# A change to a kernel

A Trainium2 kernel in raw Bass. Each change is traced through the code before it is run; then its result is given, and at the end why.

## The inputs

From the reference program:

~~~python
kernel_name = 'mk_adaln_ffn_d2_seqx_r8_5d6784'
~~~

The reference program's inputs, by name, type and shape:

~~~text
x: float32 [128, 32, 512]
cond_128: float32 [128, 128]
fside_S_0: float32 [32]
L0_cond_W0: float32 [128, 128]
L0_cond_b0: float32 [128]
L0_cond_W1: float32 [128, 128]
L0_cond_b1: float32 [128]
L0_cond_W2: float32 [128, 8]
L0_cond_b2: float32 [8]
L0_cond_weight: float32 [8, 32, 32, 1]
L0_cond_bias_k: float32 [8, 32]
L0_ffn_W_up: float32 [512, 512]
L0_ffn_gate_w: float32 [4, 512]
L0_ffn_expert_bias: float32 [4]
L0_ffn_lora_A: float32 [4, 8, 512]
L0_ffn_lora_B: float32 [4, 512, 8]
L1_cond_weight: float32 [32, 8, 9]
L1_cond_c_weight: float32 [32, 128]
L1_ffn_W_base: float32 [512, 512]
L1_ffn_b_base: float32 [512]
L1_ffn_W_gate: float32 [8, 512]
L1_ffn_A: float32 [8, 16, 512]
L1_ffn_B: float32 [8, 512, 16]
~~~

## The kernel

This version passes the check below. Parts that the changes do not touch are left out, as marked.

~~~python
from contextlib import ExitStack
import concourse.bass as bass
from concourse import mybir
ALU = mybir.AluOpType
ACT = mybir.ActivationFunctionType
AX_X = mybir.AxisListType.X
F32 = mybir.dt.float32
F32R = mybir.dt.float32r
U32 = mybir.dt.uint32
P = 128
B = 128
C = 32
H = 512
SPT = P // C
NT = B // SPT
NQ = 4
NM = H // NQ
KC = H // P
E0, R0 = 4, 8
Z0 = E0 * R0
E1, R1 = 8, 16
KATT = 8
TAPS = 9
GROUPS = 4
GC = C // GROUPS
SLOTS = TAPS + NQ - 1
PAD = NM + 2
HALF = H // 2
L0W = H + Z0 + E0
L1W = HALF + P + E1
XQ = 16 * SPT
EARLY = 4 * P
REST = 3
LOWEST = -3.4028234663852886e38
def adaln_ffn(nc, x, cond, fside, W0, b0, W1, b1, W2, b2, wmix, bias_k, w_up, gate_w,
# ... lines 36 to 38 left out
    rows_dram = nc.dram_tensor("agg_rows", [B * C], F32, kind="Internal").ap()
    with ExitStack() as ctx:
        def sb(name, shape, dt=F32):
            return ctx.enter_context(nc.sbuf_tensor(name, shape, dt))
        def sem(name):
            return ctx.enter_context(nc.semaphore(name))
        def bank(name, banks=1):
            return ctx.enter_context(nc.psum_tensor(name, [P, banks, 512], F32))
        ps_mix, ps_conv, ps_turn, ps_ct = (bank(n) for n in ("ps_mix", "ps_conv", "ps_turn", "ps_ct"))
        ps_up, ps_base = bank("ps_up", 2), bank("ps_base", 2)
# ... lines 49 to 54 left out
        wup_raw, wbase_raw = sb("wup_raw", [P, NQ, H]), sb("wbase_raw", [P, KC, H])
        ga_raw, a1_raw, g1_raw = sb("ga_raw", [Z0 + E0, H]), sb("a1_raw", [P, H]), sb("g1_raw", [E1, H])
        lb_raw, b1m_raw = sb("lb_raw", [P, E0, NQ, R0]), sb("b1m_raw", [P, E1, NQ, R1])
        ident = sb("ident", [P, P])
# ... lines 59 to 70 left out
        biasT = sb("biasT", [P, B])
        att_b = sb("att_b", [P, NT, KATT])
        wmix_t = sb("wmix_t", [P, C, KATT])
        rows = sb("rows", [P, B * C])
        up_hi, up_lo = sb("up_hi", [P, KC, L0W], F32R), sb("up_lo", [P, KC, L0W], F32R)
        base_hi = sb("base_hi", [P, NQ, 2, L1W], F32R)
        base_lo = sb("base_lo", [P, NQ, 2, L1W], F32R)
        lb_w, lb_tmp = sb("lb_w", [3 * Z0, H], F32R), sb("lb_tmp", [3 * Z0, H], F32R)
        b1_hi, b1_lo = sb("b1_hi", [P, H], F32R), sb("b1_lo", [P, H], F32R)
        taps = sb("taps", [C, GROUPS, GC, TAPS + 2 * (NQ - 1)])
        taps_q = sb("taps_q", [C, SLOTS, C, NQ])
        conv_hi, conv_lo = sb("conv_hi", [P, SLOTS, C], F32R), sb("conv_lo", [P, SLOTS, C], F32R)
        wmix_rep = sb("wmix_rep", [C, KATT, SPT, C])
        lane_rep = sb("lane_rep", [P, SPT, C])
        lb_rep = sb("lb_rep", [P, NQ, 3, E0, R0])
        b1m_t = sb("b1m_t", [P, NQ, E1, R1])
# ... lines 87 to 92 left out
        zT = sb("zT", [3 * Z0, P], F32R)
        x1p = sb("x1p", [P, NQ, NM])
        x1b = sb("x1b", [P, 2, H])
        xq = sb("xq", [P, SPT, PAD])
        xq_hi, xq_lo = sb("xq_hi", [P, SPT, PAD], F32R), sb("xq_lo", [P, SPT, PAD], F32R)
        c32, c_hi, c_lo = sb("c32", [P, SPT, NM]), sb("c_hi", [P, NQ, P], F32R), sb("c_lo", [P, NQ, P], F32R)
# ... lines 99 to 101 left out
        hw = sb("hw", [P, E1, R1])
        hT_hi, hT_lo = sb("hT_hi", [P, P], F32R), sb("hT_lo", [P, P], F32R)
        ot = sb("ot", [P, 2, H])
        in_cond, in_mlp = sem("in_cond"), [sem(f"in_mlp{n}") for n in range(3)]
        in_mix, in_bias, in_ctx, in_conv = sem("in_mix"), sem("in_bias"), sem("in_ctx"), sem("in_conv")
        in_rows, in_b1 = sem("in_rows"), sem("in_b1")
        in_up, in_base = [sem("in_up0"), sem("in_up1")], sem("in_base")
        in_small0, in_a1, in_fside, in_gate = sem("in_small0"), sem("in_a1"), sem("in_fside"), sem("in_gate")
        x_in = [sem("x_in0"), sem("x_in1")]
        rows_out, rows_in = sem("rows_out"), [sem("rows_in0"), sem("rows_in_rest")]
        xq_in, stored = sem("xq_in"), [sem("stored0"), sem("stored1")]
        ident_zero, ident_ready, consts_ready = sem("ident_zero"), sem("ident_ready"), sem("consts_ready")
        wctx_turned, wctx_copied, table_loaded = sem("wctx_turned"), sem("wctx_copied"), sem("table_loaded")
# ... lines 115 to 121 left out
        aggb_ready, ctx_ready, attb_ready = sem("aggb_ready"), sem("ctx_ready"), sem("attb_ready")
        wmix_turned, wmix_ready, conv_turned, conv_ready = (sem("wmix_turned"), sem("wmix_ready"),
                                                            sem("conv_turned"), sem("conv_ready"))
        convhi_ready = sem("convhi_ready")
        wmix_copied, lane_copied, lb_copied, b1_copied = (sem("wmix_copied"), sem("lane_copied"),
                                                          sem("lb_copied"), sem("b1_copied"))
        fill_done, fill_hi, fill_lo = sem("fill_done"), sem("fill_hi"), sem("fill_lo")
        prod_done, gsum_done, mixw_done = sem("prod_done"), sem("gsum_done"), sem("mixw_done")
        mix_done, y32_done, yhi_done, ylo_done = sem("mix_done"), sem("y32_done"), sem("yhi_done"), sem("ylo_done")
        up_done, gate0_step, z_ready, zt_done, zT_ready = (sem("up_done"), sem("gate0_step"), sem("z_ready"),
                                                           sem("zt_done"), sem("zT_ready"))
        upgate_done, basegate_done = sem("upgate_done"), sem("basegate_done")
        lb_done, x1_done, x1b_done = sem("lb_done"), sem("x1_done"), sem("x1b_done")
        xqhi_done, xqlo_done, ct_done = sem("xqhi_done"), sem("xqlo_done"), sem("ct_done")
        conv_done, c32_done, chi_done, clo_done = sem("conv_done"), sem("c32_done"), sem("chi_done"), sem("clo_done")
        base_done, gate1_step, m81_ready, e2_ready, hw_done = (sem("base_done"), sem("gate1_step"), sem("m81_ready"),
                                                               sem("e2_ready"), sem("hw_done"))
        zhi_done, slots_ready = sem("zhi_done"), sem("slots_ready")
        ht_done, hthi_done, htlo_done = sem("ht_done"), sem("hthi_done"), sem("htlo_done")
        delta_done, out_done = sem("delta_done"), sem("out_done")
        fills = []
# ... lines 143 to 145 left out
                          up_hi[:, :, cols], up_lo[:, :, cols]))
        ga = [ga_raw[:, k * P:(k + 1) * P] for k in range(KC)]
        fills.append(((in_small0, 48), ga, KC, Z0 + E0, up_hi[:, :, H:L0W], up_lo[:, :, H:L0W]))
        LB_FILL = len(fills)
        fills.append(((lb_copied, 1), [lb_rep[:, q].rearrange("m a e r -> m (a e r)")
                                        for q in range(NQ)], NQ, NM, None, None))
        fills.append(((in_gate, 16), [g1_raw[:, q:H:NQ] for q in range(NQ)], NQ, E1,
                      base_hi[:, :, 0, HALF + P:L1W], base_lo[:, :, 0, HALF + P:L1W]))
        for q in range(NQ):
            fills.append(((in_base, 32), [wbase_raw[:, dc, q:H:NQ] for dc in range(KC)], KC, P,
                          base_hi[:, q, :, 0:HALF].rearrange("m j (k d) -> m j k d", k=2),
                          base_lo[:, q, :, 0:HALF].rearrange("m j (k d) -> m j k d", k=2)))
        fills.append(((in_a1, 16), [a1_raw[:, q:H:NQ] for q in range(NQ)], NQ, P,
                      base_hi[:, :, 0, HALF:HALF + P], base_lo[:, :, 0, HALF:HALF + P]))
        fills.append(((b1_copied, 1), [b1m_t[:, q].rearrange("m e r -> m (e r)") for q in range(NQ)], NQ, NM,
                      b1_hi[:].rearrange("p (m q) -> p q m", q=NQ), b1_lo[:].rearrange("p (m q) -> p q m", q=NQ)))
        NF = len(fills)
        NF0 = LB_FILL + 1
        NF1, NF2 = NF0 + 1, NF0 + 1 + NQ
        bank_of = [ps_up[:, 0], ps_up[:, 1], ps_base[:, 0], ps_base[:, 1], ps_ct[:, 0], ps_turn[:, 0],
                   ps_mix[:, 0, SLOTS * C:], ps_base[:, 0], ps_base[:, 1], ps_ct[:, 0], ps_conv[:, 0],
                   ps_base[:, 0], ps_base[:, 1]]
        bank_free = [None, None, None, None, (wmix_ready, 1), None,
                     (y32_done, 1), (fill_lo, 3), (fill_lo, 4), (fill_lo, 5), (ctx_ready, 1),
                     (fill_lo, 8), (fill_lo, 9)]
        assert len(bank_of) == len(bank_free) == NF
        def fill_bank(n, parts=P):
            _, _, cnt, width, hi, _ = fills[n]
            v = bank_of[n][0:parts, 0:cnt * width].rearrange("p (k d) -> p k d", k=cnt)
            if hi is not None and len(hi.shape) == 4:
                v = v.rearrange("p (j k) d -> p j k d", j=2)
            return v
        def once(tile):
            return not isinstance(tile, int) or 0 <= tile < NT
        def after(eng, sem, count):
            if not isinstance(count, int) or count > 0:
                eng.wait_ge(sem, count)
        FIRST, LAST = 4, NT - 2
        STEPS = NT + 2
        def iterate(eng, body):
            for i in range(FIRST):
                body(i, i % 2)
            with eng.Fori(FIRST // 2, LAST // 2) as pair:
                body(pair * 2, 0)
                body(pair * 2 + 1, 1)
            for i in range(LAST, STEPS):
                body(i, i % 2)
        def pair_count(i, par, off):
            return (i + (off - (par + off) % 2)) * 8 + 16
        def position_major(c):
            return c[:].rearrange("m p (b o) -> m b p o", b=SPT)
        block = ctx.enter_context(nc.Block())
        @block.sync
        def _(sp):
            def load_x(t, par):
                sp.dma_start(xt[:, par], x_rows[bass.ds(t * P, P), :]).then_inc(x_in[par], 16)
            def load_base(half):
                k2 = slice(half * KC // 2, (half + 1) * KC // 2)
                sp.dma_start(wbase_raw[:, k2], w_base.rearrange("(k p) h -> p k h", p=P)[:, k2])\
                    .then_inc(in_base, 16)
            sp.dma_start(cond_s[:], cond).then_inc(in_cond, 16)
            sp.dma_start(W0_s[:], W0).then_inc(in_mlp[0], 16)
            sp.dma_start(b0_s[:], b0.rearrange("(p a) -> p a", a=1)).then_inc(in_mlp[0], 16)
            sp.dma_start(W1_s[:], W1).then_inc(in_mlp[1], 16)
            sp.dma_start(b1_s[:], b1.rearrange("(p a) -> p a", a=1)).then_inc(in_mlp[1], 16)
            sp.dma_start(W2_s[:], W2).then_inc(in_mlp[2], 16)
            sp.dma_start(b2_s[:], b2.partition_broadcast(P)).then_inc(in_mlp[2], 16)
            sp.dma_start(biask_s[:], bias_k).then_inc(in_bias, 16)
            sp.dma_start(wmix_s[:], wmix.rearrange("k o i a -> o k (i a)")).then_inc(in_mix, 16)
            for half in range(2):
                q2 = slice(half * NQ // 2, (half + 1) * NQ // 2)
                sp.dma_start(wup_raw[:, q2], w_up.rearrange("(m q) h -> m q h", q=NQ)[:, q2])\
                    .then_inc(in_up[half], 16)
                if half == 0:
                    load_x(0, 0)
# ... lines 221 to 230 left out
            for q in range(NQ):
                sp.dma_start(fside_s[q * C:(q + 1) * C], fside.rearrange("(o a) -> o a", a=1))\
                    .then_inc(in_fside, 16)
            sp.dma_start(a1_raw[:], a1.rearrange("e r d -> (e r) d")).then_inc(in_a1, 16)
            sp.dma_start(bbase_s[:], b_base.partition_broadcast(P)).then_inc(in_rows, 16)
            def body(i, par):
                if once(i):
                    sp.wait_ge(x1_done, i + 1)
                    after(sp, xqlo_done, i)
                    for b in range(SPT):
                        sp.dma_start(xq[:, b, 1:1 + NM], x1p[b * C:(b + 1) * C]).then_inc(xq_in, 16)
                    if not isinstance(i, int) or i + 2 < NT:
                        load_x(i + 2, par)
                if isinstance(i, int) and i < REST:
                    part = (B * C - EARLY) // REST
                    cols = slice(EARLY + i * part, B * C if i == REST - 1 else EARLY + (i + 1) * part)
                    sp.dma_start(rows[:, cols], rows_dram[cols].partition_broadcast(P)).then_inc(rows_in[1], 16)
                if once(i - 2):
                    sp.wait_ge(out_done, i - 1)
                    sp.dma_start(out_rows[bass.ds((i - 2) * P, P), :], ot[:, par]).then_inc(stored[par], 16)
            iterate(sp, body)
            for par in range(2):
                sp.wait_ge(stored[par], 16 * (NT // 2))
        @block.gpsimd
        def _(pool):
            pool.memset(ident[:], 0.0).then_inc(ident_zero, 1)
            pool.wait_ge(ident_zero, 1)
            pool.affine_select(out=ident[:], in_=ident[:], compare_op=ALU.not_equal, fill=1.0, base=0,
                               pattern=[[-1, P]], channel_multiplier=1).then_inc(ident_ready, 1)
            pool.dma_start(ga_raw[0:Z0], lora_a.rearrange("e r h -> (e r) h")).then_inc(in_small0, 16)
            pool.dma_start(ga_raw[Z0:Z0 + E0], gate_w).then_inc(in_small0, 16)
            pool.dma_start(lb_raw[:].rearrange("m e q r -> m e (q r)"),
                           lora_b.rearrange("e (m q) r -> m e (q r)", q=NQ)).then_inc(in_small0, 16)
# ... lines 264 to 269 left out
            def make_prod(t):
                after(pool, gsum_done, t * 2)
                pool.tensor_tensor(prod[:], wmix_t[:], att_b[:, bass.ds(t, 1), :].to_broadcast([P, C, KATT]),
                                   ALU.mult).then_inc(prod_done, 1)
# ... lines 274 to 277 left out
            pool.wait_ge(attb_ready, 1)
            pool.wait_ge(wmix_ready, 1)
            make_prod(0)
            make_prod(1)
            pool.dma_start(b1m_raw[:].rearrange("m e q r -> m e (q r)"),
                           bb1.rearrange("e (m q) r -> m e (q r)", q=NQ)).then_inc(in_b1, 16)
            pool.wait_ge(y32_done, 1)
            pool.wait_ge(yhi_done, 1)
            pool.tensor_tensor(y_lo[:], y32[:], y_hi[:], ALU.subtract).then_inc(ylo_done, 1)
            pool.wait_ge(in_b1, 16)
            pool.tensor_copy(b1m_t[:], b1m_raw[:].rearrange("m e q r -> m q e r")).then_inc(b1_copied, 1)
            def body(i, par):
                if once(i - 1):
                    pool.wait_ge(xqhi_done, i)
                    pool.wait_ge(xq_in, i * XQ)
                    pool.tensor_tensor(xq_lo[:], xq[:], xq_hi[:], ALU.subtract).then_inc(xqlo_done, 1)
                if once(i + 2):
                    make_prod(i + 2)
                if once(i + 1):
                    pool.wait_ge(y32_done, i + 2)
                    pool.wait_ge(yhi_done, i + 2)
                    pool.tensor_tensor(y_lo[:], y32[:], y_hi[:], ALU.subtract).then_inc(ylo_done, 1)
                if isinstance(i, int) and i == 0:
                    pool.wait_ge(in_rows, 32)
                if once(i):
                    pool.wait_ge(x1_done, i + 1)
                    after(pool, out_done, i - 1)
                    pool.tensor_tensor(x1b[:, par].rearrange("p (m q) -> p m q", q=NQ),
                                       x1p[:].rearrange("p q m -> p m q"),
                                       bbase_s[:].rearrange("p (m q) -> p m q", q=NQ),
                                       ALU.add).then_inc(x1b_done, 1)
            iterate(pool, body)
        @block.scalar
        def _(act):
            act.wait_ge(ident_ready, 1)
            act.activation(h1T[:, 0:1], ident[:, 0:1], ACT.Gelu).then_inc(table_loaded, 1)
            act.wait_ge(in_mlp[0], 32)
            act.wait_ge(mlp_done, 1)
            act.wait_ge(table_loaded, 1)
            act.activation(h1T[:], ps_mix[:, 0, 0:P], ACT.Gelu, bias=b0_s[:, 0:1]).then_inc(gelu_done, 1)
            act.wait_ge(in_mlp[1], 32)
            act.wait_ge(mlp_done, 2)
            act.activation(h2T[:], ps_mix[:, 0, 0:P], ACT.Gelu, bias=b1_s[:, 0:1]).then_inc(gelu_done, 1)
            act.activation(ex[:, 0:1], ident[:, 0:1], ACT.Exp).then_inc(table_loaded, 1)
            def high_part(n):
                act.wait_ge(fill_done, n + 1)
                if n == LB_FILL:
                    v = fill_bank(n, 3 * Z0)
                    act.activation(lb_w[0:2 * Z0].rearrange("p (k d) -> p k d", k=NQ), v[0:2 * Z0],
                                   ACT.Copy).then_inc(fill_hi, 1)
                    act.activation(lb_tmp[2 * Z0:].rearrange("p (k d) -> p k d", k=NQ), v[2 * Z0:],
                                   ACT.Copy).then_inc(fill_hi, 1)
                else:
                    act.activation(fills[n][4], fill_bank(n), ACT.Copy).then_inc(fill_hi, 1)
            def y_high(t):
                act.wait_ge(y32_done, t + 1)
                act.activation(y_hi[:], y32[:], ACT.Copy).then_inc(yhi_done, 1)
            act.wait_ge(att_step, 3)
            act.wait_ge(table_loaded, 2)
            act.activation(ex[:], lg[:], ACT.Exp, bias=negm[:, 0:1], accum_out=exsum[:, 0:1]).then_inc(exp_done, 1)
            act.wait_ge(taps_ready, 1)
            for q in range(NQ):
# ... lines 340 to 343 left out
                high_part(n)
            y_high(0)
            high_part(LB_FILL)
            act.wait_ge(conv_turned, 1)
            act.activation(conv_hi[:], ps_mix[:, 0, 0:SLOTS * C].rearrange("p (s o) -> p s o", s=SLOTS),
                           ACT.Copy).then_inc(convhi_ready, 1)
            high_part(NF0)
            def body(i, par):
                if once(i - 2):
                    act.wait_ge(m81_ready, i - 1)
                    act.activation(e2[:], m81[:, 0:1], ACT.Exp, bias=m81[:, 1:2], scale=-1.0).then_inc(e2_ready, 1)
                if once(i - 1):
                    if isinstance(i, int) and i == 1:
                        act.wait_ge(consts_ready, 3)
                    act.wait_ge(xq_in, i * XQ)
                    after(act, conv_done, i - 1)
                    act.activation(xq_hi[:], xq[:], ACT.Copy).then_inc(xqhi_done, 1)
                if once(i - 2):
                    act.wait_ge(ht_done, i - 1)
                    act.activation(hT_hi[:], ps_turn[:, 0, 0:P], ACT.Copy).then_inc(hthi_done, 1)
                if isinstance(i, int) and i == 0:
                    high_part(NF1)
                    high_part(NF1 + 1)
                if once(i):
                    act.wait_ge(zt_done, i + 1)
                    act.activation(zT[:], ps_turn[0:3 * Z0, 0, 0:P], ACT.Copy).then_inc(zhi_done, 1)
                if isinstance(i, int) and i == 0:
                    for n in range(NF1 + 2, NF2):
                        high_part(n)
                if once(i - 1):
                    act.wait_ge(ct_done, i)
                    for half in range(2):
                        q2 = slice(half * NQ // 2, (half + 1) * NQ // 2)
                        act.activation(position_major(c_hi)[:, :, q2],
                                       ps_ct[:, 0].rearrange("m (b p o) -> m b p o", b=SPT, p=NQ)[:, :, q2],
                                       ACT.Copy).then_inc(chi_done, 1)
                if once(i + 1):
                    y_high(i + 1)
                if isinstance(i, int) and i == 0:
                    for n in range(NF2, NF):
                        high_part(n)
            iterate(act, body)
        @block.vector
        def _(dve):
# ... lines 388 to 398 left out
            def low_part(n):
                dve.wait_ge(fill_hi, n + 1 + (n >= LB_FILL))
                if n == LB_FILL:
                    dve.tensor_tensor(lb_w[2 * Z0:].rearrange("p (k d) -> p k d", k=NQ),
                                      fill_bank(n, 3 * Z0)[2 * Z0:],
                                      lb_tmp[2 * Z0:].rearrange("p (k d) -> p k d", k=NQ),
                                      ALU.subtract).then_inc(fill_lo, 1)
                else:
                    dve.tensor_tensor(fills[n][5], fill_bank(n), fills[n][4], ALU.subtract).then_inc(fill_lo, 1)
            def mix_sums(t, half):
                if half == 0:
                    dve.wait_ge(prod_done, t + 1)
                o2 = slice(half * C // 2, (half + 1) * C // 2)
                dve.tensor_reduce(gsum[:, o2], prod[:, o2], AX_X, ALU.add).then_inc(gsum_done, 1)
            def mix_blocks(t, half):
                if half == 0:
                    dve.wait_ge(gsum_done, t * 2 + 2)
                    after(dve, mix_done, t)
                b2 = slice(half * SPT // 2, (half + 1) * SPT // 2)
                dve.tensor_tensor(mix_w[:, b2], gsum[:].unsqueeze(1).to_broadcast([P, SPT // 2, C]),
                                  quad[:, b2].unsqueeze(2).to_broadcast([P, SPT // 2, C]), ALU.mult)\
                    .then_inc(mixw_done, 1)
            def y_sum(t):
                if isinstance(t, int) and t == EARLY // P:
                    dve.wait_ge(rows_in[1], 16 * REST)
                dve.wait_ge(mix_done, t + 1)
                after(dve, ylo_done, t)
                dve.tensor_tensor(y32[:], ps_mix[:, 0].rearrange("p (k r) -> p k r", k=KC),
                                  rows[:, bass.ds(t * P, P)].unsqueeze(1).to_broadcast([P, KC, P]),
                                  ALU.add).then_inc(y32_done, 1)
# ... lines 429 to 460 left out
            dve.wait_ge(aggb_done, 1)
            dve.tensor_copy(agg_b[:], ps_mix[:, 0, 0:C]).then_inc(aggb_ready, 1)
            dve.wait_ge(wmix_turned, 1)
            dve.tensor_copy(wmix_t[:], ps_ct[:, 0, 0:KATT * C].rearrange("p (k o) -> p o k", k=KATT))\
# ... lines 465 to 473 left out
            low_part(1)
            dve.wait_ge(wctx_turned, 1)
            dve.tensor_copy(wctxT[:], ps_conv[:, 0, 0:C].unsqueeze(1).to_broadcast([P, NQ, C])).then_inc(wctx_copied, 1)
            low_part(2)
            dve.wait_ge(rows_in[0], 16)
            y_sum(0)
            for n in range(3, NF0):
                low_part(n)
            dve.wait_ge(ctx_done, 1)
            dve.wait_ge(in_fside, 64)
            dve.tensor_scalar(biasT[:], ps_conv[:, 0, 0:B], fside_s[:, 0:1], None, ALU.add).then_inc(ctx_ready, 1)
            dve.wait_ge(convhi_ready, 1)
            dve.wait_ge(fill_hi, NF0 + 2)
            dve.tensor_tensor(conv_lo[:], ps_mix[:, 0, 0:SLOTS * C].rearrange("p (s o) -> p s o", s=SLOTS),
                              conv_hi[:], ALU.subtract).then_inc(conv_ready, 1)
            low_part(NF0)
            dve.wait_ge(in_rows, 32)
            def turned_low(t):
                dve.wait_ge(hthi_done, t + 1)
                dve.tensor_tensor(hT_lo[:], ps_turn[:, 0, 0:P], hT_hi[:], ALU.subtract).then_inc(htlo_done, 1)
            def x1_sum(t, par):
                dve.wait_ge(lb_done, t + 1)
                after(dve, xq_in, t * XQ)
                after(dve, x1b_done, t)
                dve.tensor_tensor(x1p[:].rearrange("p (j q) m -> p j q m", j=2),
                                  ps_up[:, :, 0:HALF].rearrange("p j (q m) -> p j q m", q=2),
                                  xt[:, par].rearrange("p (m j q) -> p j q m", j=2, q=2), ALU.add)\
                    .then_inc(x1_done, 1)
            def z_low(t):
                dve.wait_ge(zhi_done, t + 1)
                dve.tensor_tensor(zT[Z0:2 * Z0], ps_turn[Z0:2 * Z0, 0, 0:P], zT[Z0:2 * Z0], ALU.subtract)\
                    .then_inc(zT_ready, 1)
            G1 = 5
            G0 = 3
            slots = ps_base[:, 0, L1W:L1W + E1]
            def body(i, par):
                if once(i - 2):
                    t = i - 2
                    logits = ps_base[:, 0, HALF + P:L1W]
# ... lines 513 to 520 left out
                    dve.wait_ge(e2_ready, t + 1)
                    dve.tensor_scalar(den[:], e2[:], 1.0, None, ALU.add).then_inc(gate1_step, 1)
                    dve.wait_ge(gate1_step, t * G1 + 1)
                    dve.scalar_tensor_tensor(r1[:], slots, ix1[:, 1:2], e2[:].to_broadcast([P, E1]),
# ... lines 525 to 562 left out
                if once(i):
                    z_low(i)
                final = isinstance(i, int) and i == NT - 1
                if final:
                    x1_sum(i, par)
                if once(i - 1):
                    dve.wait_ge(conv_done, i)
                    after(dve, ct_done, i - 1)
                    for half in range(2):
                        b2 = slice(half * SPT // 2, (half + 1) * SPT // 2)
                        dve.tensor_tensor(c32[:, b2], ps_conv[:, 0].rearrange("p (b m) -> p b m", b=SPT)[:, b2],
                                          biasT[:, bass.ds((i - 1) * SPT + half * (SPT // 2), SPT // 2)].unsqueeze(2)
                                          .to_broadcast([P, SPT // 2, NM]), ALU.add).then_inc(c32_done, 1)
                if once(i - 2):
                    dve.wait_ge(delta_done, i - 1)
                    dve.wait_ge(x1b_done, i - 1)
                    after(dve, stored[par], pair_count(i, par, -4))
                    dve.tensor_tensor(ot[:, par].rearrange("p (j d) -> p j d", j=2), ps_base[:, :, 0:HALF],
                                      x1b[:, par].rearrange("p (j d) -> p j d", j=2), ALU.add)\
                        .then_inc(out_done, 1)
                if once(i) and not final:
                    x1_sum(i, par)
                if once(i - 1):
                    dve.wait_ge(chi_done, i * 2)
                    dve.tensor_tensor(position_major(c_lo),
                                      ps_ct[:, 0].rearrange("m (b p o) -> m b p o", b=SPT, p=NQ),
                                      position_major(c_hi), ALU.subtract).then_inc(clo_done, 1)
                if once(i + 1):
                    y_sum(i + 1)
                if isinstance(i, int) and i == 0:
                    for n in range(NF1 + 2, NF):
                        low_part(n)
                    dve.wait_ge(consts_ready, 1)
                    dve.wait_ge(fill_lo, NF)
                    dve.tensor_copy(slots, iota8[:]).then_inc(slots_ready, 1)
            iterate(dve, body)
        @block.tensor
        def _(pe):
            pe.wait_ge(ident_ready, 1)
            def fill(n):
                load, blocks, cnt, width, _, _ = fills[n]
                pe.wait_ge(*load)
                if bank_free[n]:
                    pe.wait_ge(*bank_free[n])
                for k, src in enumerate(blocks):
                    rows_in_, cols = src.shape[0], width
                    outp = 3 * Z0 if n == LB_FILL else P
                    mm = pe.transpose(bank_of[n][0:outp, k * cols:(k + 1) * cols], src,
                                      ident[0:rows_in_, 0:rows_in_])
                mm.then_inc(fill_done, 1)
# ... lines 613 to 638 left out
            def turn_hw(t):
                pe.wait_ge(hw_done, t + 1)
                pe.wait_ge(zT_ready, t + 2 if once(t + 1) else NT)
                pe.transpose(ps_turn[:, 0, 0:P], hw[:].rearrange("p e r -> p (e r)"), ident[:])\
                    .then_inc(ht_done, 1)
            def turn_z(t):
                pe.wait_ge(z_ready, t + 1)
                after(pe, htlo_done, t - 1)
                after(pe, zT_ready, t)
                pe.transpose(ps_turn[0:3 * Z0, 0, 0:P],
                             zm[:].rearrange("p a z -> p (a z)"),
                             ident[:]).then_inc(zt_done, 1)
            def lora_delta(t):
                pe.wait_ge(zT_ready, t + 1)
                for j in range(2):
                    mm = pe.matmul(ps_up[:, j, 0:HALF], zT[:], lb_w[:, j * HALF:(j + 1) * HALF],
                                   start=False, stop=True, skip_group_check=True)
                mm.then_inc(lb_done, 1)
            def mix(t, par):
                pe.wait_ge(x_in[par], pair_of_x(t, par))
                pe.wait_ge(mixw_done, (t + 1) * 2)
                if isinstance(t, int) and t == 1:
                    pe.wait_ge(conv_ready, 1)
                    pe.wait_ge(fill_lo, NF1)
                for k in range(KC):
                    mm = pe.matmul(ps_mix[:, 0, k * P:(k + 1) * P], xt[:, par, k * P:(k + 1) * P],
                                   mix_w[:].rearrange("p b o -> p (b o)"), start=True, stop=True)
                mm.then_inc(mix_done, 1)
            def pair_of_x(t, par):
                return (t - par) * 8 + 16
            fill(0)
            fill(1)
            pe.wait_ge(in_ctx, 16)
            pe.wait_ge(attb_ready, 1)
            pe.transpose(ps_conv[:, 0, 0:C], wctx_s[:], ident[0:C, 0:C]).then_inc(wctx_turned, 1)
            fill(2)
            pe.wait_ge(aggb_ready, 1)
            mix(0, 0)
            pe.wait_ge(wctx_copied, 1)
            pe.matmul(ps_conv[:, 0, 0:B], wctxT[:].rearrange("c p o -> c (p o)"), condT[:], start=True, stop=True)\
                .then_inc(ctx_done, 1)
            for n in range(3, NF1):
                fill(n)
            pe.wait_ge(taps_ready, 1 + NQ)
            for s in range(SLOTS):
                mm = pe.transpose(ps_mix[:, 0, s * C:(s + 1) * C],
                                  taps_q[:, SLOTS - 1 - s].rearrange("o c q -> o (c q)"), ident[0:C, 0:C])
            mm.then_inc(conv_turned, 1)
            pe.wait_ge(fill_lo, LB_FILL)
            def body(i, par):
                if once(i):
                    pe.wait_ge(yhi_done, i + 1)
                    after(pe, x1_done, i)
                    for j, cols, done in ((1, slice(HALF, L0W), upgate_done), (0, slice(0, HALF), up_done)):
# ... lines 693 to 699 left out
                        for k in range(KC):
                            mm = pe.matmul(into, y_lo[:, k], up_hi[:, k, cols], start=False,
                                           stop=(k == KC - 1), skip_group_check=True)
                        mm.then_inc(done, 1)
                if isinstance(i, int) and i == 0:
                    for n in range(NF1, NF2):
                        fill(n)
                    pe.wait_ge(fill_lo, NF0)
                if isinstance(i, int) and i == 1:
                    pe.wait_ge(consts_ready, 3)
                    pe.wait_ge(fill_lo, NF)
                    pe.wait_ge(slots_ready, 1)
                final = isinstance(i, int) and i == NT - 1
                last = isinstance(i, int) and i >= NT
                if once(i - 2) and not last:
                    turn_hw(i - 2)
                if once(i - 1):
                    pe.wait_ge(xqhi_done, i)
                    after(pe, c32_done, (i - 1) * 2)
                    for part, (rhs, weights) in enumerate(((xq_hi, (conv_hi, conv_lo)), (xq_lo, (conv_hi,)))):
                        if part == 1:
                            if last:
                                turn_hw(i - 2)
                            if final:
                                lora_delta(i)
# ... lines 725 to 727 left out
                        for w in weights:
# ... lines 729 to 734 left out
                            if final and part == 0 and w is conv_hi:
                                turn_z(i)
                    mm.then_inc(conv_done, 1)
                elif last:
                    turn_hw(i - 2)
                if once(i) and not once(i - 1):
                    turn_z(i)
                if once(i - 2):
                    pe.wait_ge(hthi_done, i - 1)
                    for n, (lhs, w) in enumerate(((hT_hi, b1_hi), (hT_hi, b1_lo), (hT_lo, b1_hi))):
                        if n == 2:
                            pe.wait_ge(htlo_done, i - 1)
                        for j in range(2):
                            mm = pe.matmul(ps_base[:, j, 0:HALF], lhs[:], w[:, j * HALF:(j + 1) * HALF],
                                           start=False, stop=(n == 2), skip_group_check=True)
                    mm.then_inc(delta_done, 1)
                if once(i) and not final:
                    lora_delta(i)
                if once(i - 1):
                    after(pe, clo_done, i - 1)
                    for b in range(SPT):
                        if b % (SPT // 2) == 0:
                            pe.wait_ge(c32_done, (i - 1) * 2 + 1 + b // (SPT // 2))
                        mm = pe.transpose(ps_ct[:, 0, b * P:(b + 1) * P], c32[:, b], ident[:])
                    mm.then_inc(ct_done, 1)
                if once(i + 1):
                    mix(i + 1, 1 - par)
                if isinstance(i, int) and i == 0:
                    for n in range(NF2, NF):
                        fill(n)
                if once(i - 1):
                    after(pe, out_done, i - 1)
                    for j, width, done in ((0, L1W, basegate_done), (1, HALF, base_done)):
                        for q in range(NQ):
                            if j == 0 and q % (NQ // 2) == 0:
                                pe.wait_ge(chi_done, (i - 1) * 2 + 1 + q // (NQ // 2))
                            for w in (base_hi, base_lo):
                                pe.matmul(ps_base[:, j, 0:width], c_hi[:, q], w[:, q, j, 0:width],
                                          start=(q == 0 and w is base_hi), stop=False, skip_group_check=True)
                        if j == 0:
                            pe.wait_ge(clo_done, i)
                        for q in range(NQ):
                            mm = pe.matmul(ps_base[:, j, 0:width], c_lo[:, q], base_hi[:, q, j, 0:width],
                                           start=False, stop=(q == NQ - 1), skip_group_check=True)
                        mm.then_inc(done, 1)
            iterate(pe, body)
_INS = ['x', 'cond_128', 'fside_S_0', 'L0_cond_W0', 'L0_cond_b0', 'L0_cond_W1', 'L0_cond_b1', 'L0_cond_W2',
# ... lines 782 to 784 left out
def kernel(**inputs):
# ... lines 786 to 791 left out
    for name in _INS:
        a = _np.ascontiguousarray(inputs[name])
        arrays[f"in_{name}"] = a
        args.append(nc.dram_tensor(f"in_{name}", a.shape, _mybir.dt.from_np(a.dtype), kind="ExternalInput").ap())
    out = nc.dram_tensor("out_x", (B, C, H), F32, kind="ExternalOutput")
# ... lines 797 to 799 left out
~~~

## The check

Each version is built for the chip and then run in the instruction-level simulator with its race detector on. The run must end, and the outputs must be finite and agree with the reference within bounds. A version can fail by a data race, a semaphore race, a deadlock, NaN or inf, wrong values, a read of memory that it has not written, or a refusal by the build. The simulator fills memory that was never written with NaN and refuses most reads of bytes that still belong to an earlier tile.

## Change 1, to the kernel above

~~~diff
--- before.py
+++ after.py
@@ -77,6 +77,7 @@
         base_lo = sb("base_lo", [P, NQ, 2, L1W], F32R)
         lb_w, lb_tmp = sb("lb_w", [3 * Z0, H], F32R), sb("lb_tmp", [3 * Z0, H], F32R)
         b1_hi, b1_lo = sb("b1_hi", [P, H], F32R), sb("b1_lo", [P, H], F32R)
+        base_p, a1_p, g1_p = sb("base_p", [P, KC, H]), sb("a1_p", [P, H]), sb("g1_p", [E1, H])
         taps = sb("taps", [C, GROUPS, GC, TAPS + 2 * (NQ - 1)])
         taps_q = sb("taps_q", [C, SLOTS, C, NQ])
         conv_hi, conv_lo = sb("conv_hi", [P, SLOTS, C], F32R), sb("conv_lo", [P, SLOTS, C], F32R)
@@ -105,7 +106,7 @@
         in_cond, in_mlp = sem("in_cond"), [sem(f"in_mlp{n}") for n in range(3)]
         in_mix, in_bias, in_ctx, in_conv = sem("in_mix"), sem("in_bias"), sem("in_ctx"), sem("in_conv")
         in_rows, in_b1 = sem("in_rows"), sem("in_b1")
-        in_up, in_base = [sem("in_up0"), sem("in_up1")], sem("in_base")
+        in_up, in_base = [sem("in_up0"), sem("in_up1")], [sem("in_base0"), sem("in_base1")]
         in_small0, in_a1, in_fside, in_gate = sem("in_small0"), sem("in_a1"), sem("in_fside"), sem("in_gate")
         x_in = [sem("x_in0"), sem("x_in1")]
         rows_out, rows_in = sem("rows_out"), [sem("rows_in0"), sem("rows_in_rest")]
@@ -126,6 +127,7 @@
         wmix_copied, lane_copied, lb_copied, b1_copied = (sem("wmix_copied"), sem("lane_copied"),
                                                           sem("lb_copied"), sem("b1_copied"))
         fill_done, fill_hi, fill_lo = sem("fill_done"), sem("fill_hi"), sem("fill_lo")
+        basep_ready, a1p_ready, g1p_ready = sem("basep_ready"), sem("a1p_ready"), sem("g1p_ready")
         prod_done, gsum_done, mixw_done = sem("prod_done"), sem("gsum_done"), sem("mixw_done")
         mix_done, y32_done, yhi_done, ylo_done = sem("mix_done"), sem("y32_done"), sem("yhi_done"), sem("ylo_done")
         up_done, gate0_step, z_ready, zt_done, zT_ready = (sem("up_done"), sem("gate0_step"), sem("z_ready"),
@@ -149,25 +151,26 @@
         LB_FILL = len(fills)
         fills.append(((lb_copied, 1), [lb_rep[:, q].rearrange("m a e r -> m (a e r)")
                                         for q in range(NQ)], NQ, NM, None, None))
-        fills.append(((in_gate, 16), [g1_raw[:, q:H:NQ] for q in range(NQ)], NQ, E1,
-                      base_hi[:, :, 0, HALF + P:L1W], base_lo[:, :, 0, HALF + P:L1W]))
-        for q in range(NQ):
-            fills.append(((in_base, 32), [wbase_raw[:, dc, q:H:NQ] for dc in range(KC)], KC, P,
-                          base_hi[:, q, :, 0:HALF].rearrange("m j (k d) -> m j k d", k=2),
-                          base_lo[:, q, :, 0:HALF].rearrange("m j (k d) -> m j k d", k=2)))
-        fills.append(((in_a1, 16), [a1_raw[:, q:H:NQ] for q in range(NQ)], NQ, P,
+        for k in range(KC):
+            cols = slice(k * P, (k + 1) * P)
+            fills.append(((basep_ready, KC), [base_p[:, dc, cols] for dc in range(KC)], KC, P,
+                          base_hi[:, k, :, 0:HALF].rearrange("m j (k d) -> m j k d", k=2),
+                          base_lo[:, k, :, 0:HALF].rearrange("m j (k d) -> m j k d", k=2)))
+        fills.append(((a1p_ready, 1), [a1_p[:, k * P:(k + 1) * P] for k in range(KC)], KC, P,
                       base_hi[:, :, 0, HALF:HALF + P], base_lo[:, :, 0, HALF:HALF + P]))
         fills.append(((b1_copied, 1), [b1m_t[:, q].rearrange("m e r -> m (e r)") for q in range(NQ)], NQ, NM,
                       b1_hi[:].rearrange("p (m q) -> p q m", q=NQ), b1_lo[:].rearrange("p (m q) -> p q m", q=NQ)))
+        fills.append(((g1p_ready, 1), [g1_p[:, k * P:(k + 1) * P] for k in range(KC)], KC, E1,
+                      base_hi[:, :, 0, HALF + P:L1W], base_lo[:, :, 0, HALF + P:L1W]))
         NF = len(fills)
-        NF0 = LB_FILL + 1
-        NF1, NF2 = NF0 + 1, NF0 + 1 + NQ
+        NF1 = LB_FILL + 1
+        NF2 = NF1 + KC
         bank_of = [ps_up[:, 0], ps_up[:, 1], ps_base[:, 0], ps_base[:, 1], ps_ct[:, 0], ps_turn[:, 0],
-                   ps_mix[:, 0, SLOTS * C:], ps_base[:, 0], ps_base[:, 1], ps_ct[:, 0], ps_conv[:, 0],
-                   ps_base[:, 0], ps_base[:, 1]]
+                   ps_base[:, 0], ps_base[:, 1], ps_ct[:, 0], ps_conv[:, 0],
+                   ps_base[:, 0], ps_base[:, 1], ps_ct[:, 0]]
         bank_free = [None, None, None, None, (wmix_ready, 1), None,
-                     (y32_done, 1), (fill_lo, 3), (fill_lo, 4), (fill_lo, 5), (ctx_ready, 1),
-                     (fill_lo, 8), (fill_lo, 9)]
+                     (fill_lo, 3), (fill_lo, 4), (fill_lo, 5), (ctx_ready, 1),
+                     (fill_lo, 7), (fill_lo, 8), (fill_lo, 9)]
         assert len(bank_of) == len(bank_free) == NF
         def fill_bank(n, parts=P):
             _, _, cnt, width, hi, _ = fills[n]
@@ -202,7 +205,7 @@
             def load_base(half):
                 k2 = slice(half * KC // 2, (half + 1) * KC // 2)
                 sp.dma_start(wbase_raw[:, k2], w_base.rearrange("(k p) h -> p k h", p=P)[:, k2])\
-                    .then_inc(in_base, 16)
+                    .then_inc(in_base[half], 16)
             sp.dma_start(cond_s[:], cond).then_inc(in_cond, 16)
             sp.dma_start(W0_s[:], W0).then_inc(in_mlp[0], 16)
             sp.dma_start(b0_s[:], b0.rearrange("(p a) -> p a", a=1)).then_inc(in_mlp[0], 16)
@@ -246,7 +249,7 @@
                     cols = slice(EARLY + i * part, B * C if i == REST - 1 else EARLY + (i + 1) * part)
                     sp.dma_start(rows[:, cols], rows_dram[cols].partition_broadcast(P)).then_inc(rows_in[1], 16)
                 if once(i - 2):
-                    sp.wait_ge(out_done, i - 1)
+                    sp.wait_ge(out_done, (i - 1) * 2)
                     sp.dma_start(out_rows[bass.ds((i - 2) * P, P), :], ot[:, par]).then_inc(stored[par], 16)
             iterate(sp, body)
             for par in range(2):
@@ -281,9 +284,23 @@
             make_prod(1)
             pool.dma_start(b1m_raw[:].rearrange("m e q r -> m e (q r)"),
                            bb1.rearrange("e (m q) r -> m e (q r)", q=NQ)).then_inc(in_b1, 16)
+            def chunk_rows(w):
+                return w.rearrange("d (k m q) -> d k q m", k=KC, q=NQ)
+            def by_chunk(w):
+                return w.rearrange("d (k q m) -> d k q m", k=KC, q=NQ)
+            pool.wait_ge(in_base[0], 16)
+            for dc in range(KC // 2):
+                pool.tensor_copy(by_chunk(base_p[:, dc]), chunk_rows(wbase_raw[:, dc])).then_inc(basep_ready, 1)
             pool.wait_ge(y32_done, 1)
             pool.wait_ge(yhi_done, 1)
             pool.tensor_tensor(y_lo[:], y32[:], y_hi[:], ALU.subtract).then_inc(ylo_done, 1)
+            pool.wait_ge(in_base[1], 16)
+            for dc in range(KC // 2, KC):
+                pool.tensor_copy(by_chunk(base_p[:, dc]), chunk_rows(wbase_raw[:, dc])).then_inc(basep_ready, 1)
+            pool.wait_ge(in_a1, 16)
+            pool.tensor_copy(by_chunk(a1_p[:]), chunk_rows(a1_raw[:])).then_inc(a1p_ready, 1)
+            pool.wait_ge(in_gate, 16)
+            pool.tensor_copy(by_chunk(g1_p[:]), chunk_rows(g1_raw[:])).then_inc(g1p_ready, 1)
             pool.wait_ge(in_b1, 16)
             pool.tensor_copy(b1m_t[:], b1m_raw[:].rearrange("m e q r -> m q e r")).then_inc(b1_copied, 1)
             def body(i, par):
@@ -301,7 +318,7 @@
                     pool.wait_ge(in_rows, 32)
                 if once(i):
                     pool.wait_ge(x1_done, i + 1)
-                    after(pool, out_done, i - 1)
+                    after(pool, out_done, (i - 1) * 2)
                     pool.tensor_tensor(x1b[:, par].rearrange("p (m q) -> p m q", q=NQ),
                                        x1p[:].rearrange("p q m -> p m q"),
                                        bbase_s[:].rearrange("p (m q) -> p m q", q=NQ),
@@ -347,7 +364,6 @@
             act.wait_ge(conv_turned, 1)
             act.activation(conv_hi[:], ps_mix[:, 0, 0:SLOTS * C].rearrange("p (s o) -> p s o", s=SLOTS),
                            ACT.Copy).then_inc(convhi_ready, 1)
-            high_part(NF0)
             def body(i, par):
                 if once(i - 2):
                     act.wait_ge(m81_ready, i - 1)
@@ -361,6 +377,12 @@
                 if once(i - 2):
                     act.wait_ge(ht_done, i - 1)
                     act.activation(hT_hi[:], ps_turn[:, 0, 0:P], ACT.Copy).then_inc(hthi_done, 1)
+                if once(i - 1):
+                    act.wait_ge(conv_done, i)
+                    after(act, ct_done, (i - 1) * 2)
+                    for b in range(SPT):
+                        act.activation(c32[:, b], ps_conv[:, 0, b * NM:(b + 1) * NM], ACT.Identity,
+                                       bias=biasT[:, bass.ds((i - 1) * SPT + b, 1)]).then_inc(c32_done, 1)
                 if isinstance(i, int) and i == 0:
                     high_part(NF1)
                     high_part(NF1 + 1)
@@ -371,7 +393,7 @@
                     for n in range(NF1 + 2, NF2):
                         high_part(n)
                 if once(i - 1):
-                    act.wait_ge(ct_done, i)
+                    act.wait_ge(ct_done, i * 2)
                     for half in range(2):
                         q2 = slice(half * NQ // 2, (half + 1) * NQ // 2)
                         act.activation(position_major(c_hi)[:, :, q2],
@@ -477,16 +499,14 @@
             low_part(2)
             dve.wait_ge(rows_in[0], 16)
             y_sum(0)
-            for n in range(3, NF0):
+            for n in range(3, NF1):
                 low_part(n)
             dve.wait_ge(ctx_done, 1)
             dve.wait_ge(in_fside, 64)
             dve.tensor_scalar(biasT[:], ps_conv[:, 0, 0:B], fside_s[:, 0:1], None, ALU.add).then_inc(ctx_ready, 1)
             dve.wait_ge(convhi_ready, 1)
-            dve.wait_ge(fill_hi, NF0 + 2)
             dve.tensor_tensor(conv_lo[:], ps_mix[:, 0, 0:SLOTS * C].rearrange("p (s o) -> p s o", s=SLOTS),
                               conv_hi[:], ALU.subtract).then_inc(conv_ready, 1)
-            low_part(NF0)
             dve.wait_ge(in_rows, 32)
             def turned_low(t):
                 dve.wait_ge(hthi_done, t + 1)
@@ -503,6 +523,20 @@
                 dve.wait_ge(zhi_done, t + 1)
                 dve.tensor_tensor(zT[Z0:2 * Z0], ps_turn[Z0:2 * Z0, 0, 0:P], zT[Z0:2 * Z0], ALU.subtract)\
                     .then_inc(zT_ready, 1)
+            def turn_c(t):
+                after(dve, clo_done, t)
+                for half in range(2):
+                    dve.wait_ge(c32_done, t * SPT + (half + 1) * (SPT // 2))
+                    dve.transpose(ps_ct[:, 0, half * HALF:(half + 1) * HALF],
+                                  c32[:, half * (SPT // 2):(half + 1) * (SPT // 2)].rearrange("p b m -> p (b m)"))\
+                        .then_inc(ct_done, 1)
+            def out_sum(i, par, j):
+                if j == 0:
+                    dve.wait_ge(delta_done, i - 1)
+                    dve.wait_ge(x1b_done, i - 1)
+                    after(dve, stored[par], pair_count(i, par, -4))
+                dve.tensor_tensor(ot[:, par, j * HALF:(j + 1) * HALF], ps_base[:, j, 0:HALF],
+                                  x1b[:, par, j * HALF:(j + 1) * HALF], ALU.add).then_inc(out_done, 1)
             G1 = 5
             G0 = 3
             slots = ps_base[:, 0, L1W:L1W + E1]
@@ -566,20 +600,10 @@
                 if final:
                     x1_sum(i, par)
                 if once(i - 1):
-                    dve.wait_ge(conv_done, i)
-                    after(dve, ct_done, i - 1)
-                    for half in range(2):
-                        b2 = slice(half * SPT // 2, (half + 1) * SPT // 2)
-                        dve.tensor_tensor(c32[:, b2], ps_conv[:, 0].rearrange("p (b m) -> p b m", b=SPT)[:, b2],
-                                          biasT[:, bass.ds((i - 1) * SPT + half * (SPT // 2), SPT // 2)].unsqueeze(2)
-                                          .to_broadcast([P, SPT // 2, NM]), ALU.add).then_inc(c32_done, 1)
+                    turn_c(i - 1)
                 if once(i - 2):
-                    dve.wait_ge(delta_done, i - 1)
-                    dve.wait_ge(x1b_done, i - 1)
-                    after(dve, stored[par], pair_count(i, par, -4))
-                    dve.tensor_tensor(ot[:, par].rearrange("p (j d) -> p j d", j=2), ps_base[:, :, 0:HALF],
-                                      x1b[:, par].rearrange("p (j d) -> p j d", j=2), ALU.add)\
-                        .then_inc(out_done, 1)
+                    out_sum(i, par, 0)
+                    out_sum(i, par, 1)
                 if once(i) and not final:
                     x1_sum(i, par)
                 if once(i - 1):
@@ -659,7 +683,6 @@
                 pe.wait_ge(mixw_done, (t + 1) * 2)
                 if isinstance(t, int) and t == 1:
                     pe.wait_ge(conv_ready, 1)
-                    pe.wait_ge(fill_lo, NF1)
                 for k in range(KC):
                     mm = pe.matmul(ps_mix[:, 0, k * P:(k + 1) * P], xt[:, par, k * P:(k + 1) * P],
                                    mix_w[:].rearrange("p b o -> p (b o)"), start=True, stop=True)
@@ -704,7 +727,7 @@
                 if isinstance(i, int) and i == 0:
                     for n in range(NF1, NF2):
                         fill(n)
-                    pe.wait_ge(fill_lo, NF0)
+                    pe.wait_ge(fill_lo, NF1)
                 if isinstance(i, int) and i == 1:
                     pe.wait_ge(consts_ready, 3)
                     pe.wait_ge(fill_lo, NF)
@@ -715,7 +738,7 @@
                     turn_hw(i - 2)
                 if once(i - 1):
                     pe.wait_ge(xqhi_done, i)
-                    after(pe, c32_done, (i - 1) * 2)
+                    after(pe, c32_done, (i - 1) * SPT)
                     for part, (rhs, weights) in enumerate(((xq_hi, (conv_hi, conv_lo)), (xq_lo, (conv_hi,)))):
                         if part == 1:
                             if last:
@@ -750,21 +773,14 @@
                     mm.then_inc(delta_done, 1)
                 if once(i) and not final:
                     lora_delta(i)
-                if once(i - 1):
-                    after(pe, clo_done, i - 1)
-                    for b in range(SPT):
-                        if b % (SPT // 2) == 0:
-                            pe.wait_ge(c32_done, (i - 1) * 2 + 1 + b // (SPT // 2))
-                        mm = pe.transpose(ps_ct[:, 0, b * P:(b + 1) * P], c32[:, b], ident[:])
-                    mm.then_inc(ct_done, 1)
                 if once(i + 1):
                     mix(i + 1, 1 - par)
                 if isinstance(i, int) and i == 0:
                     for n in range(NF2, NF):
                         fill(n)
                 if once(i - 1):
-                    after(pe, out_done, i - 1)
                     for j, width, done in ((0, L1W, basegate_done), (1, HALF, base_done)):
+                        after(pe, out_done, (i - 2) * 2 + 1 + j)
                         for q in range(NQ):
                             if j == 0 and q % (NQ // 2) == 0:
                                 pe.wait_ge(chi_done, (i - 1) * 2 + 1 + q // (NQ // 2))
~~~

### Trace

1. Hunks in order.
- New SBUF: `base_p`, `a1_p`, `g1_p`. `in_base` becomes two semaphores, and `basep_ready`, `a1p_ready`, `g1p_ready` are added.
- Fills 6..12 are now base chunks 0..3, a1, b1, g1. `bank_of` and `bank_free` are renumbered, `NF0` goes, and `NF1`=6.
- SP and Pool scale `out_done` by 2. Pool gains permuting copies.
- ACT drops `high_part(NF0)`, gains the `c32` Identity writes (`c32_done` +4 per tile), and waits `ct_done` at `i * 2`.
- DVE drops the `fill_hi` wait and `low_part(NF0)`. It gains `turn_c` (a Vector transpose into `ps_ct`) and `out_sum` in two halves, and loses the `c32` adds.
- PE loses the `c32` transposes and the `fill_lo` wait in `mix`. It rescales the `c32_done` wait and waits `out_done` per bank.

2. Does the Vector transpose give the right layout? The Trainium skill's VectorE page says it transposes 32×32 blocks only. Input is partition (q,o), columns (b,m). Block output is partition q*32+r, columns b*128+k*32+o, holding m=k*32+r. The hidden index is then h=(k*32+r)*4+q. The weights use `"d (k m q) -> d k q m"`, so h=k*128+m*4+q lands at k*128+q*32+m, and the transpose of chunk k puts it on partition q*32+m. Both sides name the same h. `position_major` keeps k as the second dimension of `c_hi`. The values agree.

3. Is its operand legal? Input and output are [128,256] fp32. The skill's table names SBUF as this path's destination, while its PSUM page lets VectorE write 4-byte dtypes. Whether the builder accepts a PSUM destination is not settled by any printed line, so a small refusal risk stays.

4. Fill counts. Four up fills, ga=4, LB=5, base=6..9, a1=10, b1=11, g1=12, so NF=13 with 13 banks.
- Fill 6 reuses `ps_base` 0 after fill 2 (`fill_lo` 3), fill 7 after fill 3 (4), and fill 8 uses `ps_ct` after fill 4 (5).
- Fill 9 uses `ps_conv` after `ctx_ready`. Fills 10, 11 and 12 follow fills 6, 7 and 8 (7, 8, 9).

Each reuse is covered. `ps_mix` holds no fill now, so dropping the `fill_lo` wait leaves `conv_ready` to guard `mix(1)`, and it is incremented after both readers.

5. Start-up order. Pool waits `in_base[0]` before `y_lo(0)`, and PE needs `ylo_done`. No printed SP line before those loads depends on `y_lo`; lines 221-230 are left out. Pool then copies the second half, a1, g1 and b1, none waiting on PE's body. Each has its load wait, and each copy increments a semaphore that a fill waits for. At i=0 PE issues `mix(1)` before fill 12, so `y_sum(1)` runs and `low_part(8)` brings `fill_lo` to 9. No cycle there.

6. `out_done` now counts two per tile. SP at i=2 waits for 2. PE at i=2 waits for 1 before bank 0 and 2 before bank 1, which are the two halves of `out_sum` for tile 0. At i=1 the counts are -1 and 0, skipped by `after`. Middle trip i=10: 17 and 18, both tile 8. Consistent.

7. `c32` and `ps_ct` hazards. ACT writes tile t after `ct_done` 2t. PE rewrites `ps_conv` after `c32_done` 4(i-1). DVE rewrites `ps_ct` after `clo_done`, which followed `chi_done`. `biasT` reaches ACT through `ctx_ready` → PE's fill 9 wait → `conv_done`. Before tile 0, `dve.wait_ge(fill_lo, NF)` closes fill 12's use of `ps_ct`. All ordered.

8. Does the new ACT wait fit the order of the other queues? In ACT body i the sequence is now: hT_hi; `act.wait_ge(conv_done, i)`; four `c32` activations; then `act.wait_ge(zt_done, i + 1)` and the zT copy incrementing `zhi_done`. So `zhi_done` i+1 now comes behind `conv_done` i. Formerly only DVE waited in body i for `conv_done` i, after `z_low(i)` had been issued.
- Middle trip i=10: PE runs the convolution of tile 9 and `mm.then_inc(conv_done, 1)`, and `lora_delta(10)` comes later under `if once(i) and not final`. ACT gets `conv_done`=10, writes `c32`, then copies zT. No cycle.
- i=1: same shape; the convolution needs `xqhi_done` 1, issued earlier on ACT.

9. Last full tile. NT=128/4=32, so `final` is true at i=31, a Python integer since LAST=30. PE's convolution loop there holds, at `part == 1`, `if final: lora_delta(i)`, before the matmuls of that part and before `conv_done` reaches 31. `lora_delta(31)` opens with `pe.wait_ge(zT_ready, 32)`.
- `zT_ready` gets one increment per tile from `z_low`; the 32nd is `z_low(31)`, behind `dve.wait_ge(zhi_done, 32)`.
- The 32nd `zhi_done` is ACT's zT copy in body 31, now behind `act.wait_ge(conv_done, 31)`.
- The 31st `conv_done` is on PE's last matmul of that convolution, behind `lora_delta(31)`.

10. Can another increment break the ring? `conv_done` stands at 30 after body 30, one per body from i=1. `turn_z(31)` is issued at part 0, so `zt_done` reaches 32, but ACT has not got to that wait. Lines 725-734 are left out, yet the printed `lora_delta(i)` precedes `mm.then_inc(conv_done, 1)` in any case. The ring PE → DVE → ACT → PE is closed on every schedule.

11. i=32: `turn_hw(30)` sits inside the convolution, but ACT's `ht_done` wait precedes its `conv_done` wait, so that one would have been fine. It is not reached.

12. Weighing: the layout, fill, bank and `out_done` changes all hold. The wait cycle at i=31 is certain. The only earlier competitor is a build refusal over the Vector transpose into PSUM or ACT's register-offset bias, which no printed line supports. The forecast is a deadlock in the final tile's body.

Verdict before the run: it deadlocks (chance of passing: 3 in 100).

### Result

The version failed with a data race.

~~~text
PsumBankConflict: PSUM bank conflict (core 0): DVE READ(ps_mix) and the earlier PE WRITE(ps_mix) both use PSUM bank 0, partitions 0-31, and nothing orders them: the earlier instruction is PE instruction #51 and engine DVE is only synchronized with PE instructions through #32.
Prior Instruction I-1325 :  PE Matmult out=[dt.float32@ps_mix_set+160:[[512, 128], [1, 32]]] in=[dt.float32@ident_set:[[128, 32], [1, 32]], dt.float32@taps_q_set+768:[[1536, 32], [1, 128]]] start_tensor_calc=True stop_tensor_calc=True is_transpose=True tile_size=(32, 128) tile_position=(0, 0) 
Current Instruction I-700 : DVE TensorTensor wait:S[mix_done]>=1 out=[dt.float32@y32_set:[[512, 128], [1, 512]]] in=[dt.float32@ps_mix_set:[[512, 128], [1, 512]], dt.float32@rows_set:[[4096, 128], [0, 4], [1, 128]]] op=AluOpType.add  update:S[y32_done]++1
~~~

## Trying a fix

The DVE instruction waiting for `mix_done` 1 is `y_sum(0)`, reading `ps_mix`. The PE write at `ps_mix_set+160` is the s=5 transpose (5 * C = 160) of `taps_q`. PE is ahead by program order, but nothing ties it to that read. Formerly `fill(6)` in `range(3, NF1)` waited for `(y32_done, 1)` before these transposes. The change moved fill 6 to `ps_base`, so that wait vanished; `taps_ready` does not cover `y32`. PE must wait for `y32_done` 1 before the first transpose, since `conv_ready` comes only after them. Printed reuses of `ps_mix` elsewhere keep their guards. Separately, steps 8 to 10 find a wait ring at i=31: ACT's `conv_done` wait precedes the `zT` copy that `lora_delta(31)` needs. Moving the `c32` block behind that copy opens it.

~~~diff
--- before.py
+++ after.py
@@ -378,4 +378,10 @@
                     act.wait_ge(ht_done, i - 1)
                     act.activation(hT_hi[:], ps_turn[:, 0, 0:P], ACT.Copy).then_inc(hthi_done, 1)
+                if isinstance(i, int) and i == 0:
+                    high_part(NF1)
+                    high_part(NF1 + 1)
+                if once(i):
+                    act.wait_ge(zt_done, i + 1)
+                    act.activation(zT[:], ps_turn[0:3 * Z0, 0, 0:P], ACT.Copy).then_inc(zhi_done, 1)
                 if once(i - 1):
                     act.wait_ge(conv_done, i)
@@ -384,10 +390,4 @@
                         act.activation(c32[:, b], ps_conv[:, 0, b * NM:(b + 1) * NM], ACT.Identity,
                                        bias=biasT[:, bass.ds((i - 1) * SPT + b, 1)]).then_inc(c32_done, 1)
-                if isinstance(i, int) and i == 0:
-                    high_part(NF1)
-                    high_part(NF1 + 1)
-                if once(i):
-                    act.wait_ge(zt_done, i + 1)
-                    act.activation(zT[:], ps_turn[0:3 * Z0, 0, 0:P], ACT.Copy).then_inc(zhi_done, 1)
                 if isinstance(i, int) and i == 0:
                     for n in range(NF1 + 2, NF2):
@@ -704,4 +704,5 @@
                 fill(n)
             pe.wait_ge(taps_ready, 1 + NQ)
+            pe.wait_ge(y32_done, 1)
             for s in range(SLOTS):
                 mm = pe.transpose(ps_mix[:, 0, s * C:(s + 1) * C],
~~~

The wait puts the `taps_q` transposes behind the read by `y_sum(0)`, which needs only `mix(0)`, an earlier PE instruction, so no ring arises. At i=31 the `zT` copy no longer waits for `conv_done`, and `c32` still precedes the `ct_done` wait. Counts and space stay the same. The residual risks are the left-out lines, the Vector transpose into PSUM and a further race that the first message hid. Chance of passing: 83 in 100.

The patched version passed the check.

The pass confirms that the two edits together suffice; it ran only in the simulator, not on a chip. The wait cures the race, giving up overlap of the `taps_q` transposes with `y_sum(0)`. The ACT move puts `c32` behind the `zT` copy; no run tested it alone. The forecast's "needs only `mix(0)`" is false: `y_sum(0)` also waits for `rows_in[0]` and follows `low_part(2)` on DVE. No printed line makes those depend on the transposes. The lines that start the load for `rows_in[0]` are left out, but the patched run ended, so no ring arose there.

## Why change 1 failed

The deciding rule, from the Trainium skill's PSUM page, is that a TensorE write and a VectorE read of one bank and quadrant must be ordered. Before the change, the `bank_free` entry `(y32_done, 1)` of the fill in `ps_mix[:, 0, SLOTS * C:]` also protected the transposes issued after it.

The second rule is that a wait in an in-order queue delays all behind it, so it must not stand ahead of work that its own increment needs.

The fault is real on a chip too. The PSUM page says such overlap raises `PSUM_COLLISION` and gives wrong reads. Even without overlap, a transpose landing first destroys mix sums that `y_sum(0)` still needs.

The trace in hindsight. Step 4 stopped short. It said "`ps_mix` holds no fill now, so dropping the `fill_lo` wait leaves `conv_ready` to guard `mix(1)`". That is true, but it guards only `mix(1)`. The step checked each new reuse and never asked what the removed `(y32_done, 1)` had protected. The old entry, the old range ending at fill 6 and the taps loop after it were all printed. Step 12 then said that the fill and bank changes "all hold" and named a build refusal as "the only earlier competitor". Both were false, and the forecast of a deadlock missed the race that came first.

The ring of steps 8 to 10 still follows from the printed code. The failing run did not show it, since the race in start-up comes first. The patched version does not have it: its `zT` copy stands before the `conv_done` wait. The refusal doubted in step 3 did not occur; the simulator ran.

To carry over. When a change moves or deletes work that carried a wait, list each wait that went with it and check every later access that the wait ordered, such as a later write on that queue to the same bank, not only the moved work and its new place.
